# A change to a kernel

A Trainium2 kernel in raw Bass. Each change is traced through the code before it is run; then its result is given, and at the end why.

## The inputs

From the reference program:

~~~python
kernel_name = 'mk_audio_tower_d1_tok_aud1d768_r4_af593a'
~~~

The reference program's inputs, by name, type and shape:

~~~text
x: float32 [4, 120000]
L0_tok_cw0: float32 [128, 1, 10]
L0_tok_cb0: float32 [128]
L0_tok_gw0: float32 [128]
L0_tok_gb0: float32 [128]
L0_tok_cw1: float32 [128, 128, 3]
L0_tok_cb1: float32 [128]
L0_tok_gw1: float32 [128]
L0_tok_gb1: float32 [128]
L0_tok_cw2: float32 [128, 128, 3]
L0_tok_cb2: float32 [128]
L0_tok_gw2: float32 [128]
L0_tok_gb2: float32 [128]
L0_tok_cw3: float32 [128, 128, 3]
L0_tok_cb3: float32 [128]
L0_tok_gw3: float32 [128]
L0_tok_gb3: float32 [128]
L0_tok_cw4: float32 [128, 128, 3]
L0_tok_cb4: float32 [128]
L0_tok_gw4: float32 [128]
L0_tok_gb4: float32 [128]
L0_tok_cw5: float32 [128, 128, 2]
L0_tok_cb5: float32 [128]
L0_tok_gw5: float32 [128]
L0_tok_gb5: float32 [128]
L0_tok_pw: float32 [192, 128]
L0_tok_pb: float32 [192]
L0_attn_W_Q: float32 [12, 192, 64]
L0_attn_b_Q: float32 [12, 64]
L0_attn_W_K: float32 [12, 192, 64]
L0_attn_b_K: float32 [12, 64]
L0_attn_W_V: float32 [12, 192, 64]
L0_attn_b_V: float32 [12, 64]
L0_attn_W_O: float32 [12, 64, 192]
L0_attn_b_O: float32 [192]
L0_ffn_gate_w: float32 [192, 8]
L0_ffn_gate_b: float32 [8]
L0_ffn_w1: float32 [8, 192, 768]
L0_ffn_b1: float32 [8, 768]
L0_ffn_w2: float32 [8, 768, 192]
L0_ffn_b2: float32 [8, 192]
~~~

## The kernel

This version passes the check below. Parts that the changes do not touch are left out, as marked.

~~~python
from contextlib import ExitStack
import numpy as np
import concourse.bass as bass
from concourse import mybir
BATCH, SAMPLES = 4, 120000
COLS, PITCH = 125, 126
ROWS = [192, 96, 48, 24, 12, 6]
CONV_LAYERS, CH, GROUP = 6, 128, 4
TAPS0, STRIDE0 = 10, 5
PER_COL = SAMPLES // COLS
SUB, NBLK = 6, 32
WIN = STRIDE0 * (SUB - 1) + TAPS0
WSCALE = 64.0
BLK_STEP = SUB * STRIDE0
D, HEADS, DH, EXPERTS, FF = 192, 12, 64, 8, 768
D1 = D - 128
PAIRS = HEADS // 2
TOK = ROWS[5] * COLS
SEQ = TOK - 1
TT = -(-TOK // 128)
LASTM = TOK - 128 * (TT - 1)
# ... lines 22 to 32 left out
REGION = 3200
# ... lines 34 to 36 left out
LINE = 2 * PITCH
RING_ROWS = 48
PIECE = 8 * PITCH
# ... lines 40 to 50 stand in the diff
    out, r = [], 0
    while r < ROWS[layer]:
        c = 3 if layer == 5 else 2 if r < 4 and layer > 1 else 4
        out.append((r, c))
# ... lines 55 to 57 left out
NORM_CHUNKS = {1: [5, 4] + [8] * 10 + [7], 2: [5, 4] + [8] * 4 + [7], 3: [5, 4, 8, 7], 4: [6, 6], 5: [6]}
PIECES = 24
def chunk_rows(layer, c):
    first = sum(NORM_CHUNKS[layer][:c])
# ... lines 62 to 85 left out
    return [("conv", b, layer, n), ("ev", b, layer, n), ("bn", b, layer, n)]
def first_half(b):
# ... lines 88 to 96 stand in the diff
            if p == 0:
                out.append(("halo", b, 0))
    for t in range(20, len(CONVS[1])):
        out += conv_steps(b, 1, t)
    return out + group_steps(b, 1)
def second_half(b):
    out = []
    for layer in range(1, 5):
        n, held = 0, []
        for c in range(len(NORM_CHUNKS[layer])):
            out += [("norm", b, layer, c), ("hi", b, layer, c), (low_kind(b, layer, c), b, layer, c)]
            if c == 0:
                out.append(("halo", b, layer))
            have = sum(chunk_rows(layer, c)) - 1
            while n < len(CONVS[layer + 1]) and min(conv_needs(layer + 1, n), ROWS[layer] - 1) <= have:
                out.append(("conv", b, layer + 1, n))
                out += held
                held = [("ev", b, layer + 1, n), ("bn", b, layer + 1, n)]
                n += 1
        out += held
        assert n == len(CONVS[layer + 1])
        out += group_steps(b, layer + 1)
    out.append(("norm5", b))
    for n in range(3):
        out += [("emb", b, n), ("embc", b, n)]
    out += [("ln1", b), ("ln1p", b), ("xn1", b)]
    for a in range(3):
        out += [("xtr", b, a), ("xtrc_act" if a == 1 else "xtrc_dve", b, a)]
# ... lines 125 to 144 stand in the diff
    out = []
    if n + 1 < BATCH * PAIRS:
        out.append(("wsplit",) + pair(n + 1))
# ... lines 148 to 201 stand in the diff
        out += [("wo", b, n), ("woc", b, n)]
    out += [("ln2", b), ("ln2p", b), ("xn2", b)]
    for half in range(2):
        out += [("tr", b, 0, half), ("trc", b, 0, half), ("tr", b, 1, half), ("trc1", b, 1, half)]
    out += [("gate", b), ("gatec", b), ("rank", b), ("rankc", b), ("xrow", b)]
    return out + [("scat", b, t) for t in range(TT)]
EXPERT_STEPS = 4 * EXPERTS
def expert_step(k):
    out = [(f"lde{(k + 1) % 2}", k + 1)] if k + 1 < EXPERT_STEPS else []
    return [("ehi", k), ("elo", k)] + out
def pe_cost(step):
    kind = step[0]
# ... lines 214 to 230 stand in the diff
def units(steps):
    out = []
    for step in steps:
        if not out or pe_cost(step):
# ... lines 235 to 263 stand in the diff
            side += samples_steps(b + 1) + first_half(b + 1) + second_half(b + 1)
        else:
# ... lines 266 to 275 stand in the diff
    assert _step not in PLACE, _step
    _counts[_step[0]] = _counts.get(_step[0], 0) + 1
    PLACE[_step] = _counts[_step[0]]
def nth(*step):
    return PLACE[step]
# ... lines 281 to 291 stand in the diff
    after = kind in ("wo", "tr", "gate", "rank")
    return "P" if b == (BATCH - 1 if after else 0) else "T"
def emptied_by(step):
    kind = step[0]
# ... lines 296 to 300 left out
SLOT, TURN = {}, {}
def take_turns():
    used, holder = {}, {}
    for step in ORDER:
# ... lines 305 to 314 stand in the diff
        used[ring] = n + 1
        SLOT[step] = ring[n % len(ring)]
        TURN[step] = holder.get(SLOT[step])
        holder[SLOT[step]] = emptied_by(step)
take_turns()
STAGE_OF, STAGE_TURN = {}, {}
def stage_turns():
    taken = []
    for step in ORDER:
# ... lines 324 to 327 left out
        else:
            continue
        n = len(taken)
        STAGE_OF[b, layer, piece] = n % STAGES
# ... lines 332 to 338 stand in the diff
    out = []
    for engine in ("dve", "pool"):
        mine = [c for c in range(piece + 1) if low_engine(b, layer, c) == engine]
        if mine:
            out.append(("lo_" + engine, b, layer, mine[-1]))
    return out
def audio_tower(nc, ins, out):
# ... lines 346 to 351 left out
    with ctx:
        def sb(name, shape, dt=fp32):
            return ctx.enter_context(nc.sbuf_tensor(name, shape, dt))
        def sem(name):
            return ctx.enter_context(nc.semaphore(name))
        ident = sb("ident", [128, 128])
# ... lines 358 to 397 left out
        lnr = sb("lnr", [128, TT])
        lnv = sb("lnv", [128, TT])
# ... lines 400 to 405 stand in the diff
        best = sb("best", [128, TT])
        region_first = sb("region_first", [128, EXPERTS])
# ... lines 408 to 411 left out
        rank = sb("rank", [128, TT, EXPERTS])
# ... lines 413 to 420 left out
        COMMON = 2 * Y1
        AT_STAGE = COMMON + RING_ROWS * PITCH
# ... lines 423 to 430 stand in the diff
        def take(n):
            a = arena[:, cursor[0]:cursor[0] + n]
            cursor[0] += n
            return a
# ... lines 435 to 439 left out
        per_batch = []
        for par in range(2):
            at = par * Y1
            own = {}
            own["ys"] = {l: arena[:, at:at + (ROWS[l] + 1) * PITCH] for l in range(1, CONV_LAYERS)}
            own["hs"] = {l: as_lines(y) for l, y in own["ys"].items()}
            cursor[0] = at
            own["rows"] = take(TT * ROW).rearrange("p (t r) -> p t r", r=ROW)
# ... lines 448 to 455 stand in the diff
            own["xn_parts"] = take(TT * D).bitcast(fp16).rearrange("p (t a d) -> p t a d", t=TT, a=3)
            own["xnt0"], own["xnt1"] = take(TOK), take(TOK)
# ... lines 458 to 466 left out
        stacks = []
        for _ in range(2):
            stacks.append({"q": take(TOK).bitcast(fp16).rearrange("p (h t) -> p h t", h=2),
                           "k": take(TOK).bitcast(fp16).rearrange("p (h t) -> p h t", h=2),
                           "q_aug": take(TT * 128).bitcast(fp16).rearrange("p (h t) -> p h t", h=2),
                           "k_aug": take(TOK).bitcast(fp16).rearrange("p (h t) -> p h t", h=2)})
        full = take(TOK)
        q_parts = take(TOK).bitcast(fp16).rearrange("p (a t) -> p a t", a=2)
# ... lines 475 to 481 stand in the diff
        cw0pad = take(SUB * 3 * WIN // 2).bitcast(fp16).rearrange("p (m k) -> p m k", m=SUB)
        pwn = take(2 * CH).rearrange("p (a c) -> p a c", a=2)
# ... lines 484 to 517 left out
        ps = ctx.enter_context(nc.psum_tensor("ps", [128, 8 * 512], fp32))
        def bank(k):
            return ps[:, 512 * k:512 * k + 512]
        def slot(step):
            return bank(SLOT[step])
        S = {kind: sem(kind) for kind in dict.fromkeys(step[0] for step in ORDER)}
# ... lines 524 to 540 left out
        tail_cleared = sem("tail_cleared")
# ... lines 542 to 552 left out
        def done(step):
            return S[step[0]], nth(*step) * 16 * DMAS.get(step[0], 0) or nth(*step)
# ... lines 555 to 568 left out
        def _(sp):
# ... lines 570 to 613 left out
            def load_expert(k):
                e, part = divmod(k, 4)
# ... lines 616 to 627 left out
                else:
# ... lines 629 to 631 left out
                    for half in (slice(0, 64), slice(64, 128)):
                        sp.dma_start(halves[half, :, :], rows[half, :, :]).then_inc(loaded, 16)
# ... lines 634 to 654 left out
            sp.dma_start(wo, ins["L0_attn_W_O"].rearrange("(a h) m d -> (h m) a d", h=2)).then_inc(wo_loaded, 16)
            def clear_ends():
# ... lines 657 to 659 left out
                for e in range(EXPERTS):
                    end = sp.value_load(ends[0:1, e:e + 1], min_val=REGION * e, max_val=REGION * e + BATCH * SEQ)
                    sp.dma_start(slot_dram[bass.ds(end, 128), :], empty_slot).then_inc(slots_cleared, 16)
            for step in ORDER:
# ... lines 664 to 680 left out
                    load_expert(*args)
                elif kind == "scat" and args == (BATCH - 1, 0):
# ... lines 683 to 689 stand in the diff
                    sp.dma_start(w1_tail[D1:D1 + 2, :, :], b1_dram.rearrange("a (e f) -> a e f", e=EXPERTS)
                                 ).then_inc(experts_loaded, 16)
                    sp.dma_start(b2_tail[D1:D1 + 2, :, :], b2_dram.rearrange("a (e d) -> a e d", e=EXPERTS)
                                 ).then_inc(experts_loaded, 16)
            sp.wait_ge(*done(("scat", BATCH - 1, TT - 1)))
# ... lines 695 to 706 left out
        def _(pool):
# ... lines 708 to 718 left out
            const(g.affine_select(out=causal_b[:, :], in_=causal_b[:, :], compare_op=ALU.is_ge, fill=MASKED,
                                  base=0, pattern=[[-1, 128]], channel_multiplier=1))
            const(g.memset(group_avg[:, :], 1.0 / GROUP))
            const(g.affine_select(out=group_avg[:, :], in_=group_avg[:, :], compare_op=ALU.is_ge, fill=0.0,
                                  base=0, pattern=[[-GROUP, 128 // GROUP], [0, GROUP]], channel_multiplier=1))
            const(g.affine_select(out=group_avg[:, :], in_=group_avg[:, :], compare_op=ALU.is_ge, fill=0.0,
                                  base=GROUP - 1, pattern=[[GROUP, 128 // GROUP], [0, GROUP]],
# ... lines 726 to 743 left out
            def split_weights(b, p):
                pool.wait_ge(*done(("ldw", b, p)))
                if b or p:
                    pool.wait_ge(*done(("v",) + pair(PAIRS * b + p - 1) + (1,)))
# ... lines 748 to 751 left out
                g.tensor_tensor(wqkv1[:, :, :], wqkv1[:, :, :], times, ALU.mult).then_inc(wscaled, 1)
# ... lines 753 to 756 left out
            def split_heads(b, p, w):
                step = ("psplit", b, p, w)
                pool.wait_ge(*done(("pev", b, p, w, 1)))
                if b or p:
                    pool.wait_ge(*done(("stk0",) + pair(PAIRS * b + p - 1)))
                    pool.wait_ge(*done(("stk1",) + pair(PAIRS * b + p - 1)))
                once = ones_col[:, :].to_broadcast([128, TOK])
                parts = k_parts if w else q_parts
                g.tensor_tensor(parts[:, 0, :], full, once, ALU.mult).then_inc(psplit_high, 1)
                pool.wait_ge(psplit_high, nth(*step))
                g.tensor_tensor(parts[:, 1, :], full, parts[:, 0, :], ALU.subtract).then_inc(S["psplit"], 1)
            for step in ORDER:
                kind, args = step[0], step[1:]
                if kind == "lo_pool":
                    b, layer, piece = args
                    src, high, low = piece_view(b, layer, piece)
                    pool.wait_ge(*done(("hi",) + args))
                    g.tensor_tensor(low, src, high, ALU.subtract).then_inc(S["lo_pool"], 1)
# ... lines 775 to 784 left out
                elif kind == "scat":
# ... lines 786 to 788 left out
                    pool.indirect_dma_start(out=slot_dram,
                                            out_offset=bass.IndirectOffsetOnAxis(ap=slots[0:rows, t:t + 1], axis=0),
# ... lines 791 to 797 stand in the diff
                    moe = [0]
                    def moe_const(ins_):
# ... lines 800 to 823 left out
        def _(act):
            a = nc.scalar
            act.wait_ge(setup_full, 6)
            src = bank(2).bitcast(fp16)[0:3 * WIN, 0:SUB * CH].rearrange("p (m c) -> p m c", m=SUB)
            a.activation(cw0f[:, :], bank(3)[0:TAPS0, 0:CH], ACT.Copy)
            a.activation(cw0t[:, :, :], src, ACT.Copy).then_inc(setup_act, 1)
            act.wait_ge(setup_full, 7)
            a.activation(pwt[:, :], bank(4)[:, 0:D], ACT.Copy).then_inc(setup_act, 1)
            act.wait_ge(params_loaded, 16 * n_dmas[params_loaded])
            for step in ORDER:
                kind, args = step[0], step[1:]
                if kind == "gelu0":
# ... lines 836 to 840 left out
                    act.wait_ge(*done(("conv0",) + args))
                    half = 4 * PITCH
                    a.activation(stages[:, STAGE_OF[b, 0, piece], half * k:half * k + half],
                                 slot(("conv0",) + args)[:, 0:half], ACT.Gelu_apprx_tanh,
                                 bias=affine[:, b % 2, 0, 1:2], scale=affine[:, b % 2, 0, 0:1]
                                 ).then_inc(S["gelu0"], 1)
                elif kind == "norm":
# ... lines 848 to 852 left out
                    first, rows = chunk_rows(layer, c)
                    src = per_batch[b % 2]["ys"][layer][:, first * PITCH:(first + rows) * PITCH]
                    a.activation(stages[:, STAGE_OF[b, layer, c], 0:rows * PITCH], src, ACT.Gelu_apprx_tanh,
                                 bias=affine[:, b % 2, layer, 1:2], scale=affine[:, b % 2, layer, 0:1]
                                 ).then_inc(S["norm"], 1)
# ... lines 858 to 871 left out
                elif kind == "norm5":
                    (b,) = args
                    act.wait_ge(*done(("gaff2", b, 5)))
                    src = per_batch[b % 2]["ys"][5][:, 0:ROWS[5] * PITCH].rearrange("p (r c) -> p r c", c=PITCH)
                    a.activation(per_batch[b % 2]["h5t"].rearrange("p (c r) -> p r c", r=ROWS[5]), src[:, :, 0:COLS],
                                 ACT.Gelu_apprx_tanh, bias=affine[:, b % 2, 5, 1:2], scale=affine[:, b % 2, 5, 0:1]
                                 ).then_inc(S["norm5"], 1)
                elif kind == "xtrc_act":
                    b, n = args
                    act.wait_ge(*done(("xtr", b, n)))
                    a.activation(per_batch[b % 2]["xt_parts"][:, n, :], slot(("xtr", b, n)).bitcast(fp16)[:, 0:TOK],
                                 ACT.Copy).then_inc(S[kind], 1)
                elif kind == "pev":
                    b, p, w, half = args
                    act.wait_ge(*done(("proj",) + args))
# ... lines 887 to 889 left out
                    a.activation(full[:, half * HALF:half * HALF + HALF], slot(("proj",) + args)[:, 0:HALF],
                                 ACT.Identity, bias=bqkv[:, w, p:p + 1], scale=(1.0 if w else SCALE) / WSCALE
                                 ).then_inc(S["pev"], 1)
                elif kind == "vc":
# ... lines 894 to 908 stand in the diff
                    if (b, p, h) != (0, 0, 0):
                        act.wait_ge(*done(("md0", b, p) if h else ("md1",) + pair(PAIRS * b + p - 1)))
                    a.activation(mrow[0:2 * TT, 0:128], slot(("mt",) + args).bitcast(fp16)[0:2 * TT, 0:128], ACT.Copy
                                 ).then_inc(S["mc"], 1)
# ... lines 913 to 927 stand in the diff
                    n = min(3 * 128, TOK - 3 * 128 * half)
                    a.activation(per_batch[b % 2]["xnt1"][0:D1, 3 * 128 * half:3 * 128 * half + n],
                                 slot(("tr",) + args)[0:D1, 0:n], ACT.Copy).then_inc(S["trc1"], 1)
                elif kind == "ehi":
                    (k,) = args
                    e, part = divmod(k, 4)
                    act.wait_ge(*done((f"lde{k % 2}", k)))
                    if part < 2:
                        dst = (w1_hi0 if part == 0 else w1_rest)[:, e, :]
                        a.activation(dst, raw[k % 2], ACT.Copy, scale=WSCALE).then_inc(S["ehi"], 1)
                    else:
                        if k < 4:
                            act.wait_ge(*done(("xn1", BATCH - 1)))
                        c = FC // 2 * (part - 2)
                        a.activation(w2[:, e, c:c + FC // 2, 0, :],
                                     raw[k % 2][:, 0:W2H].rearrange("p (c d) -> p c d", d=D), ACT.Copy, scale=WSCALE
                                     ).then_inc(S["ehi"], 1)
            def take_hidden(j):
# ... lines 946 to 948 left out
                src = ps[:, 1024 * (1 + j % 2):1024 * (1 + j % 2) + FF]
                a.activation(hid[j % 2], src, ACT.Gelu, scale=1.0 / WSCALE).then_inc(hid_taken, 1)
            def take_hidt(j):
# ... lines 952 to 954 left out
                a.activation(hidt[j % 2][:, 0, :, :], ps[:, 512 * 6:512 * 6 + FF].rearrange("p (c t) -> p c t", c=FC),
                             ACT.Copy).then_inc(hidt_high, 1)
            act.wait_ge(*done(("gatec", BATCH - 1)))
# ... lines 958 to 963 left out
        def _(dve):
# ... lines 965 to 994 left out
            for l in range(1, CONV_LAYERS):
                taps = 2 if l == 5 else 3
                dve.wait_ge(setup_full, l)
                src = bank((l - 1) % 2)[:, 0:taps * CH].rearrange("p (k c) -> p k c", k=taps)
# ... lines 999 to 1109 left out
            for step in ORDER:
# ... lines 1111 to 1119 left out
                elif kind == "xtc":
# ... lines 1121 to 1124 left out
                    src = slot(("xt",) + args).bitcast(fp16)[0:3 * WIN, 0:8 * PITCH]
                    v.tensor_copy(xt[:, 8 * i:8 * i + 8, :].rearrange("p n c -> p (n c)"), src).then_inc(S["xtc"], 1)
                elif kind in ("gramc", "tapsc"):
                    of = (kind[:4],) + args
# ... lines 1129 to 1140 left out
                elif kind == "hi":
                    b, layer, piece = args
                    src, high, low = piece_view(b, layer, piece)
# ... lines 1144 to 1149 left out
                    else:
                        dve.wait_ge(*done(("norm", b, layer, piece)))
                    v.tensor_copy(high, src).then_inc(S["hi"], 1)
                elif kind == "lo_dve":
                    b, layer, piece = args
                    src, high, low = piece_view(b, layer, piece)
                    dve.wait_ge(*done(("hi",) + args))
                    v.tensor_tensor(low, src, high, ALU.subtract).then_inc(S["lo_dve"], 1)
                elif kind == "halo":
# ... lines 1159 to 1161 left out
                    dve.wait_ge(*done(("hi", b, layer, 0)))
                    if layer:
                        rows = per_batch[b % 2]["hs"][layer]
                        end = rows[:, ROWS[layer], :]
                    else:
                        rows, end = ring, halo0[:, 0, :]
                    first = rows[:, 0:2, :].rearrange("p r c -> p (r c)")[:, 1:1 + LINE]
                    v.tensor_copy(end, first).then_inc(S["halo"], 1)
                elif kind == "bn":
                    row_stats(*args)
                elif kind == "embc":
                    b, part = args
# ... lines 1174 to 1188 left out
                elif kind == "xtrc_dve":
                    b, n = args
                    dve.wait_ge(*done(("xtr", b, n)))
                    v.tensor_copy(per_batch[b % 2]["xt_parts"][:, n, :], slot(("xtr", b, n)).bitcast(fp16)[:, 0:TOK]
                                  ).then_inc(S[kind], 1)
                elif kind == "ready":
# ... lines 1195 to 1201 stand in the diff
                        m = tile_rows(i)
                        v.tensor_tensor(h[0:m, i, :], h[0:m, i, :], bo_b[0:m, :], ALU.add)
                elif kind == "mx":
                    b, p, h, c = args
                    i, lo, hi = S1_CHUNKS[c]
                    m = tile_rows(i)
                    dve.wait_ge(*done(("s1",) + args))
                    v.reduce_max(smax[0:m, h, c:c + 1], slot(("s1",) + args)[0:m, 0:hi - lo], AX.X
                                 ).then_inc(S["mx"], 1)
                elif kind == "mp":
                    b, p, h = args
                    dve.wait_ge(*done(("mx", b, p, h, N_S1 - 1)))
                    if (b, p, h) != (0, 0, 0):
                        dve.wait_ge(*done(("mt", b, p, 0) if h else ("mt",) + pair(PAIRS * b + p - 1) + (1,)))
                    v.tensor_scalar(top[:, 0:4], smax[:, h, 0:4], -1.0 / MAX_SCALE, None, ALU.mult)
                    chain(v.tensor_tensor(smax[:, h, 4:6], smax[:, h, 4:6], smax[:, h, 6:8], ALU.max))
                    chain(v.tensor_scalar(top[:, 4:6], smax[:, h, 4:6], -1.0 / MAX_SCALE, None, ALU.mult))
# ... lines 1219 to 1237 stand in the diff
                    h = per_batch[b % 2]["h"]
                    take_token_rows(b, ("wo", b, part), lambda i, k, m: h[0:m, i, :] if k == 1 else h[:, i:i + 2, :],
# ... lines 1240 to 1244 left out
                elif kind == "trc":
                    b, _, half = args
                    dve.wait_ge(*done(("tr",) + args))
                    n = min(3 * 128, TOK - 3 * 128 * half)
                    v.tensor_copy(per_batch[b % 2]["xnt0"][:, 3 * 128 * half:3 * 128 * half + n],
                                  slot(("tr",) + args)[:, 0:n]).then_inc(S["trc"], 1)
                elif kind == "gatec":
                    (b,) = args
                    of = ("gate", b)
                    dve.wait_ge(*done(of))
                    src = slot(of)[:, 0:TT * EXPERTS].rearrange("p (t e) -> p t e", e=EXPERTS)
# ... lines 1256 to 1270 left out
                elif kind == "rankc":
                    (b,) = args
                    of = ("rank", b)
                    dve.wait_ge(*done(of))
# ... lines 1275 to 1305 left out
                elif kind == "elo":
                    (k,) = args
                    e, part = divmod(k, 4)
# ... lines 1309 to 1369 left out
        def _(pe):
# ... lines 1371 to 1435 left out
            for step in ORDER:
# ... lines 1437 to 1499 left out
                elif kind == "proj":
                    b, p, w, half = args
# ... lines 1502 to 1508 left out
                elif kind == "v":
                    b, p, half = args
                    pe.wait_ge(*done(("wsplit", b, p)))
                    for i in range(3):
                        m = tile_rows(3 * half + i)
                        first = 128 * (3 * half + i)
# ... lines 1515 to 1518 left out
                elif kind == "s1":
                    b, p, h, c = args
                    i, lo, hi = S1_CHUNKS[c]
# ... lines 1522 to 1525 left out
                    mine = slice(128 * i, 128 * i + m)
# ... lines 1527 to 1534 left out
                elif kind == "mt":
                    b, p, h = args
                    pe.wait_ge(*done(("mp",) + args))
                    last = t.transpose(slot(step).bitcast(fp16)[0:2 * TT, 0:128],
                                       mparts[:, :, :].rearrange("p a t -> p (a t)"), ident_h[:, :])
                elif kind == "s2":
                    b, p, h, c = args
                    j, lo, hi = S2_CHUNKS[c]
                    m = tile_rows(j)
                    st = stacks[p % 2]
                    if c == 0:
                        pe.wait_ge(*done((f"md{h}", b, p)))
                    mine = slice(128 * j, 128 * j + m)
                    dst = slot(step)[0:m, 0:hi - lo]
                    diagonal = lo == 128 * j
                    t.matmul(dst, st["k"][:, h, mine], st["q"][:, h, lo:hi], start=True, stop=False)
                    last = t.matmul(dst, st["k_aug"][:, h, mine], st["q_aug"][:, h, lo:hi], start=False,
                                    stop=not diagonal)
# ... lines 1553 to 1573 stand in the diff
                        for p in range(PAIRS):
                            last = t.matmul(slot(step)[0:m, k * D:(k + 1) * D],
                                            per_batch[b % 2]["zt"][:, p, 128 * i:128 * i + m], wo[:, p, :],
                                            start=p == 0, stop=p == PAIRS - 1)
                elif kind == "tr":
                    b, part, half = args
# ... lines 1580 to 1588 left out
                elif kind == "gate":
# ... lines 1590 to 1592 left out
                    for i in range(TT):
                        m = tile_rows(i)
                        dst = slot(step)[0:m, EXPERTS * i:EXPERTS * (i + 1)]
                        mine = slice(128 * i, 128 * i + m)
# ... lines 1597 to 1616 left out
            def make_hidden(j, e):
# ... lines 1618 to 1621 left out
                for lo in range(0, FF, 512):
                    hi = min(lo + 512, FF)
# ... lines 1624 to 1674 left out
    arrays, args = {}, {}
# ... lines 1676 to 1678 left out
        args[name] = nc.dram_tensor(f"in_{name}", a.shape, mybir.dt.from_np(a.dtype), kind="ExternalInput").ap()
# ... lines 1680 to 1683 left out
~~~

## The check

Each version is built for the chip and then run in the instruction-level simulator with its race detector on. The run must end, and the outputs must be finite and agree with the reference within bounds. A version can fail by a data race, a semaphore race, a deadlock, NaN or inf, wrong values, a read of memory that it has not written, or a refusal by the build. The simulator fills memory that was never written with NaN and refuses most reads of bytes that still belong to an earlier tile. The race detector takes semaphore waits and drains, with what follows from them, as order. Queue order serves between TensorE's matmuls and transposes, except in the row-tile case below; on another engine it does not order a compute instruction's write after an earlier compute instruction's read, whatever the distance. It also counts as data races, when nothing orders them, two engines on one PSUM bank and 32-partition quadrant, reads included; two matmuls from different row tiles of one tiling mode into one bank and quadrant; and two Pool instructions in which different Q7 cores both read or both write the same 16 partitions, the cores being counted from each operand's start partition. A wait on an engine's compute instruction covers its earlier compute instructions. Most reads of SBUF or PSUM bytes last written under another tensor's name are refused, padding included.

## Change 1, to the kernel above

~~~diff
--- before.py
+++ after.py
@@ -40,11 +40,12 @@
 STAGES = 3
 ROW_BUFS, X_BUFS = 6, 3
 SPLIT_AT = 512
-P_BUFS = 3
 S1_CHUNKS = [(i, 0, min(128 * (i + 1), SPLIT_AT)) for i in range(TT)] + [(4, SPLIT_AT, 640), (5, SPLIT_AT, TOK)]
-S2_CHUNKS = ([(j, 128 * j, SPLIT_AT) for j in range(4)] + [(j, max(SPLIT_AT, 128 * j), TOK) for j in range(TT)])
+S2_CHUNKS = [(0, 0, 512), (0, 512, TOK), (1, 128, 640), (1, 640, TOK)] + [(j, 128 * j, TOK) for j in range(2, TT)]
 N_S1, N_S2 = len(S1_CHUNKS), len(S2_CHUNKS)
-SLOTS = 2 * N_S2
+LAST_CHUNK = [1, 3, 4, 5, 6, 7]
+ZC = DH + 1
+HEADS_ALL = BATCH * HEADS
 def tile_rows(i):
     return LASTM if i == TT - 1 else 128
 def convs_of(layer):
@@ -88,9 +89,10 @@
     out = []
     for j in range(8):
         for i in range(3):
+            for k in range(2):
+                out += [("conv0", b, 3 * j + i, k), ("gelu0", b, 3 * j + i, k)]
+        for i in range(3):
             p, t = 3 * j + i, 3 * j - 4 + i
-            for k in range(2):
-                out += [("conv0", b, p, k), ("gelu0", b, p, k)]
             if t >= 0 and j:
                 out += conv_steps(b, 1, t)
             out += [("hi", b, 0, p), (low_kind(b, 0, p), b, 0, p)]
@@ -125,20 +127,20 @@
     return out + [("ready", b)]
 def pair(n):
     return divmod(n, PAIRS)
+def head(k):
+    n, h = divmod(k, 2)
+    return pair(n) + (h,)
 def project(n, part):
     w, half = divmod(part, 2)
     step = pair(n) + (w, half)
     return [("proj",) + step, ("pev",) + step] + ([("psplit",) + pair(n) + (w,)] if half else [])
 def values(n, half):
     return [("v",) + pair(n) + (half,), ("vc",) + pair(n) + (half,)]
-def scores(n, h, first, end):
-    out = []
-    for c in range(first, end):
-        out += [("s1",) + pair(n) + (h, c), ("mx",) + pair(n) + (h, c)]
-    return out
-def max_column(n, h):
-    own = pair(n) + (h,)
-    return [("mt",) + own, ("mc",) + own, (f"md{h}",) + pair(n)]
+def scores(k, c):
+    return [("s1",) + head(k) + (c,), ("mx",) + head(k) + (c,)]
+def max_column(k):
+    b, p, h = head(k)
+    return [("mt", b, p, h), ("mc", b, p, h), (f"md{h}", b, p)]
 def stacked(n):
     return [("stk0",) + pair(n), ("stk1",) + pair(n)]
 def next_weights(n):
@@ -148,54 +150,50 @@
     if n + 2 < BATCH * PAIRS:
         out.append(("ldw",) + pair(n + 2))
     return out
-def first_pair():
+def z_across(n):
+    out = []
+    for half in range(2):
+        out += [("zt",) + pair(n) + (half,), ("ztev",) + pair(n) + (half,)]
+    return out
+def first_head():
     out = []
     for part in range(4):
         out += project(0, part)
     out += stacked(0) + values(0, 0) + values(0, 1) + next_weights(0)
-    for h in range(2):
-        out += scores(0, h, 0, N_S1) + [("mp", 0, 0, h)] + max_column(0, h)
+    for c in range(N_S1):
+        out += scores(0, c)
+    return out + [("mp",) + head(0)] + max_column(0)
+def burst(k):
+    out, nxt = [], k // 2 + 1
+    for c in range(N_S2):
+        out += [("s2",) + head(k) + (c,), ("ex",) + head(k) + (c,)]
+        if k + 1 < HEADS_ALL:
+            if k % 2 == 0:
+                if c < 4:
+                    out += scores(k + 1, 2 * c) + scores(k + 1, 2 * c + 1)
+                elif nxt < BATCH * PAIRS:
+                    out += project(nxt, c - 4)
+            else:
+                out += scores(k + 1, c)
+    if k % 2 == 0 and nxt < BATCH * PAIRS:
+        out += stacked(nxt)
     return out
-def z_steps(g):
-    n, s = divmod(g, SLOTS)
-    h, c = divmod(s, N_S2)
-    step = pair(n) + (h, c)
-    return [("z",) + step] + ([("zr",) + pair(n) + (h, c // 4 - c // 8)] if c in (3, N_S2 - 1) else [])
-def z_taken(g):
-    n, s = divmod(g, SLOTS)
-    h, c = divmod(s, N_S2)
-    return [("zev",) + pair(n) + (h, c // 4 - c // 8)] if c in (3, N_S2 - 1) else []
-def pair_steps(n):
-    out, nxt = [], n + 1
-    for s in range(SLOTS):
-        h, c = divmod(s, N_S2)
-        g = SLOTS * n + s
-        out += [("s2",) + pair(n) + (h, c), ("ex",) + pair(n) + (h, c)]
-        if nxt < BATCH * PAIRS:
-            if s < 4:
-                out += project(nxt, s)
-            elif s < 6:
-                out += (stacked(nxt) if s == 4 else []) + values(nxt, s - 4) + (next_weights(nxt) if s == 5 else [])
-            elif 9 <= s < 13:
-                out += scores(nxt, 0, 2 * (s - 9), 2 * (s - 9) + 2)
-            elif 14 <= s < 18:
-                out += scores(nxt, 1, 2 * (s - 14), 2 * (s - 14) + 2)
-            if s == 13:
-                out.append(("mp",) + pair(nxt) + (0,))
-            if s == 18:
-                out.append(("mp",) + pair(nxt) + (1,))
-            if s == 14:
-                out += max_column(nxt, 0)
-            if s == 19:
-                out += max_column(nxt, 1)
-        if g >= 2 and g - 2 >= SLOTS * (n - 1):
-            out += z_steps(g - 2)
-        if g >= 3:
-            out += z_taken(g - 3)
+def rest(k):
+    out, nxt = [], k // 2 + 1
+    for j in range(TT):
+        out += [("z",) + head(k) + (j,)]
+        if j == 0 and k + 1 < HEADS_ALL:
+            out.append(("mp",) + head(k + 1))
+        if j == 1 and k + 1 < HEADS_ALL:
+            out += max_column(k + 1)
+        if j == 2 and k % 2 == 0 and k:
+            out += z_across(k // 2 - 1)
+        if j in (3, 4) and k % 2 == 0 and nxt < BATCH * PAIRS:
+            out += values(nxt, j - 3)
+    out += [("zr",) + head(k), ("zev",) + head(k)]
+    if k % 2 == 0:
+        out += next_weights(nxt)
     return out
-def last_z(n):
-    g = SLOTS * (n + 1)
-    return z_steps(g - 2) + z_taken(g - 3) + z_steps(g - 1) + z_taken(g - 2) + z_taken(g - 1)
 def post(b):
     out = []
     for n in range(3):
@@ -214,17 +212,19 @@
     if kind == "conv":
         r, c = CONVS[step[2]][step[3]]
         return c * PITCH * (6 if step[2] == 5 else 9) / 2400
-    if kind in ("s1", "s2", "z"):
+    if kind in ("s1", "s2"):
         tile, lo, hi = (S1_CHUNKS if kind == "s1" else S2_CHUNKS)[step[4]]
-        return (hi - lo) * (4 if kind == "z" else 2) / 2400 + 0.05
+        return (hi - lo) * 2 / 2400 + 0.05
+    if kind == "z":
+        return (TT - step[4]) * 0.224 + (0.17 if step[4] == 0 else 0.0)
     return {"conv0": 0.22, "xt": 0.5, "gram": 7.5, "taps": 1.5, "chan": 0.2, "gmm": 0.1, "emb": 1.3, "xtr": 0.4,
-            "wo": 4.0, "tr": 0.4, "gate": 0.8, "rank": 0.2, "proj": 0.85, "v": 0.9, "mt": 0.1, "ehi": 2.0}.get(kind, 0.0)
+            "wo": 4.0, "tr": 0.4, "gate": 0.8, "rank": 0.2, "proj": 0.85, "v": 0.9, "mt": 0.1, "zt": 0.35, "ehi": 2.0}.get(kind, 0.0)
 def lag_of(step):
     kind = step[0]
     if kind == "conv" and step[2] > 1 and step[3] == 0:
         return 6.0
-    if kind == "conv0" and step[2:] == (0, 0):
-        return 4.0
+    if kind == "conv0":
+        return 4.0 if step[2:] == (0, 0) else 0.4
     if step[0] in ("emb", "wo", "tr", "xtr") and not any(step[2:]):
         return {"emb": 4.0, "wo": 4.0, "tr": 6.0, "xtr": 6.0}[kind]
     return {"taps": 1.0, "chan": 1.0, "gmm": 3.0, "gate": 1.0, "rank": 3.0}.get(kind, 0.0)
@@ -235,29 +235,32 @@
             out.append([])
         out[-1].append(step)
     return out
-def merged(main, side, after):
-    main, side = units(main), units(side)
-    total_main = sum(pe_cost(u[0]) for u in main)
+def merged(heads, side):
+    main = [(u, first, k) for k in heads for first, part in ((True, burst(k)), (False, rest(k))) for u in units(part)]
+    side = units(side)
+    total_main = sum(pe_cost(u[0]) for u, _, _ in main)
     total_side = sum(pe_cost(u[0]) + lag_of(u[0]) for u in side)
-    out, now, last, done_main, done_side, k = [], 0.0, 0.0, 0.0, 0.0, 0
-    for unit in main:
+    out, now, last, done_main, done_side, n = [], 0.0, 0.0, 0.0, 0.0, 0
+    for unit, in_burst, k in main:
         out += unit
         now += pe_cost(unit[0])
         done_main += pe_cost(unit[0])
-        if after and after not in out:
-            continue
-        while k < len(side) and now >= last + lag_of(side[k][0]) and done_side * total_main <= done_main * total_side:
-            out += side[k]
-            now += pe_cost(side[k][0])
-            done_side += pe_cost(side[k][0]) + lag_of(side[k][0])
+        while n < len(side) and now >= last + lag_of(side[n][0]) and done_side * total_main <= done_main * total_side:
+            if in_burst and any(step[0] in ("gelu0", "norm", "norm5") for step in side[n]):
+                break
+            if side[n][0][0] == "wo" and ("ztev",) + pair(k // 2 - 1) + (1,) not in out:
+                break
+            out += side[n]
+            now += pe_cost(side[n][0])
+            done_side += pe_cost(side[n][0]) + lag_of(side[n][0])
             last = now
-            k += 1
-    for unit in side[k:]:
+            n += 1
+    for unit in side[n:]:
         out += unit
     return out
 def program_order():
     out = samples_steps(0) + [("ldw", 0, 0), ("wsplit", 0, 0), ("ldw", 0, 1), ("biases",)]
-    out += first_half(0) + second_half(0) + first_pair()
+    out += first_half(0) + second_half(0) + first_head()
     for b in range(BATCH):
         side = post(b - 1) if b else []
         if b + 1 < BATCH:
@@ -266,10 +269,12 @@
             side.append(("lde0", 0))
             for k in range(EXPERT_STEPS):
                 side += expert_step(k)
-        heads = [pair_steps(PAIRS * b + p) for p in range(PAIRS)]
-        after = ("zev", b - 1, PAIRS - 1, 1, 1) if b else None
-        out += merged(sum(heads[:-1], []), side, after) + heads[-1]
-    return out + last_z(BATCH * PAIRS - 1) + post(BATCH - 1)
+        heads = range(HEADS * b, HEADS * b + HEADS)
+        with_side = HEADS - 2 if b + 1 < BATCH else HEADS
+        out += merged(heads[:with_side], side)
+        for k in heads[with_side:]:
+            out += burst(k) + rest(k)
+    return out + z_across(BATCH * PAIRS - 1) + post(BATCH - 1)
 ORDER = program_order()
 PLACE, _counts = {}, {}
 for _step in ORDER:
@@ -281,11 +286,11 @@
 PE_KINDS = {
     "conv0": "gelu0", "conv": "ev", "xt": "xtc", "gram": "gramc", "taps": "tapsc", "chan": "chanc", "gmm": "gaff",
     "emb": "embc", "xtr": None, "wo": "woc", "tr": None, "gate": "gatec", "rank": "rankc", "proj": "pev", "v": "vc",
-    "mt": "mc", "s1": "mx", "s2": "ex", "z": None}
+    "mt": "mc", "zt": "ztev", "s1": "mx", "s2": "ex", "z": None}
 RINGS = {"P": tuple(range(8)), "A": (0, 1), "E": (2, 3), "T": (6, 7)}
 def ring_of(step):
     kind, b = step[0], step[1]
-    if kind in ("proj", "v", "mt", "s1"):
+    if kind in ("proj", "v", "mt", "zt", "s1"):
         return "A"
     if kind == "s2":
         return "E"
@@ -305,10 +310,10 @@
         if step[0] not in PE_KINDS:
             continue
         if step[0] == "z":
-            b, p, h, c = step[1:]
-            SLOT[step] = 4 + (c >= 4)
-            TURN[step] = holder.get(SLOT[step]) if c in (0, 4) else None
-            holder[SLOT[step]] = ("zev", b, p, h, int(c >= 4))
+            b, p, h, j = step[1:]
+            SLOT[step] = 4 + h
+            TURN[step] = holder.get(SLOT[step]) if j == 0 else None
+            holder[SLOT[step]] = ("zev", b, p, h)
             continue
         ring = RINGS[ring_of(step)]
         n = used.get(ring, 0)
@@ -332,7 +337,6 @@
         STAGE_TURN[step] = taken[n - STAGES] if n >= STAGES else None
         taken.append((low_kind(b, layer, piece), b, layer, piece))
 stage_turns()
-S2_NO = {step: n for n, step in enumerate(s for s in ORDER if s[0] == "s2")}
 DMAS = {"ldx": 2, "ldw": 9, "stk0": 7, "stk1": 7, "md0": 2, "md1": 2, "scat": 1, "ste0": 1, "ste1": 1, "lde0": 2,
         "lde1": 2}
 def lows_before(b, layer, piece):
@@ -400,6 +404,7 @@
         neg_half = sb("neg_half", [128, TT])
         smax = sb("smax", [128, 2, N_S1])
         top = sb("top", [128, TT])
+        rinv = sb("rinv", [128, 2, TT])
         mparts = sb("mparts", [128, 2, TT], fp16)
         logits = sb("logits", [128, TT, EXPERTS])
         pick = sb("pick", [128, TT, EXPERTS])
@@ -423,8 +428,9 @@
         AT_HALO = AT_STAGE + STAGES * PIECE
         AT_HEADS = COMMON + EXPERTS * FC * D
         assert AT_HALO + PITCH <= AT_HEADS
-        VC = 3 * DH
-        HEAD_WORDS = 2 * (3 * TOK + TT * 128) + 3 * TOK + PAIRS * D + 64 + TOK
+        VC = 2 * ZC
+        LAST_TILES = sum(TOK - 128 * j for j in (4, 5))
+        HEAD_WORDS = 2 * (3 * TOK + TT * 128) + 3 * TOK + PAIRS * D + 64 + TT * 128 + LAST_TILES
         ARENA = AT_HEADS + HEAD_WORDS
         arena = sb("arena", [128, ARENA])
         cursor = [0]
@@ -448,8 +454,8 @@
             zt_at = cursor[0]
             own["zt"] = take(PAIRS * TT * 128).rearrange("p (a t) -> p a t", a=PAIRS)
             own["xt_parts"] = take(3 * TOK // 2).bitcast(fp16).rearrange("p (a t) -> p a t", a=3)
-            own["vt"] = [take(TT * VC).rearrange("p (t c) -> p t c", c=VC) for _ in range(2)]
-            own["pt"] = [take(SPLIT_AT) for _ in range(P_BUFS)]
+            own["vt"] = [take(TT * VC).rearrange("p (t h c) -> p t h c", h=2, c=ZC) for _ in range(2)]
+            own["pt"] = [take(TOK - 128 * j) for j in range(4)]
             assert cursor[0] <= at + Y1
             cursor[0] = zt_at
             own["xn"] = take(TT * D).rearrange("p (t d) -> p t d", d=D)
@@ -475,7 +481,10 @@
         k_parts = take(TOK).bitcast(fp16).rearrange("p (a t) -> p a t", a=2)
         wo = take(PAIRS * D).rearrange("p (a d) -> p a d", a=PAIRS)
         mrow = take(64).bitcast(fp16)
-        rinv = take(TOK)
+        z = take(TT * 128).rearrange("p (t c) -> p t c", c=128)
+        last_tiles = [take(TOK - 128 * j) for j in (4, 5)]
+        for own in per_batch:
+            own["pt"] += last_tiles
         assert cursor[0] <= ARENA, (cursor[0], ARENA)
         cursor[0] = 0
         cwn = [None] + [take((2 if l == 5 else 3) * CH) for l in range(1, CONV_LAYERS)]
@@ -683,7 +692,7 @@
                     clear_ends()
                 elif kind == "wo" and args == (BATCH - 1, 0):
                     sp.wait_ge(*done(("elo", EXPERT_STEPS - 1)))
-                    sp.wait_ge(*done(("s2", BATCH - 1, PAIRS - 1, 1, N_S2 - 1)))
+                    sp.wait_ge(*done(("z", BATCH - 1, PAIRS - 1, 1, TT - 1)))
                     sp.dma_start(w1_tail[0:D1, :, :], w1_rest[0:D1, :, :]).then_inc(experts_loaded, 16)
                     sp.wait_ge(tail_cleared, 2)
                     sp.wait_ge(biases_stored, 64)
@@ -791,7 +800,7 @@
                                             in_=per_batch[b % 2]["rows"][0:rows, t, :], in_offset=None
                                             ).then_inc(S["scat"], 16)
                 elif kind == "wo" and args == (BATCH - 1, 0):
-                    pool.wait_ge(*done(("s2", BATCH - 1, PAIRS - 1, 1, N_S2 - 1)))
+                    pool.wait_ge(*done(("z", BATCH - 1, PAIRS - 1, 1, TT - 1)))
                     g.memset(w1_tail[D1:128, :, :], 0.0).then_inc(tail_cleared, 1)
                     pool.wait_ge(tail_cleared, 1)
                     g.memset(b2_tail[:, :, :], 0.0).then_inc(tail_cleared, 1)
@@ -894,15 +903,13 @@
                     b, p, half = args
                     act.wait_ge(*done(("v",) + args))
                     if p >= 2:
-                        act.wait_ge(*done(("z", b, p - 2, 1, N_S2 - 1)))
+                        act.wait_ge(*done(("z", b, p - 2, 1, TT - 1)))
                     else:
                         act.wait_ge(*done(("ready", b)))
                     src = slot(("v",) + args)[:, 0:3 * 128].rearrange("p (t h c) -> p t h c", t=3, h=2)
                     own = per_batch[b % 2]["vt"][p % 2]
-                    for h in range(2):
-                        last = a.activation(own[:, 3 * half:3 * half + 3, 2 * DH * h:2 * DH * h + DH], src[:, :, h, :],
-                                            ACT.Copy, scale=1.0 / WSCALE)
-                    last.then_inc(S["vc"], 1)
+                    a.activation(own[:, 3 * half:3 * half + 3, :, 0:DH], src, ACT.Copy, scale=1.0 / WSCALE
+                                 ).then_inc(S["vc"], 1)
                 elif kind == "mc":
                     b, p, h = args
                     act.wait_ge(*done(("mt",) + args))
@@ -913,15 +920,20 @@
                 elif kind == "ex":
                     b, p, h, c = args
                     j, lo, hi = S2_CHUNKS[c]
-                    n = S2_NO[("s2",) + args]
-                    if n >= P_BUFS:
-                        act.wait_ge(S["z"], n - P_BUFS + 1)
+                    if b or p or h:
+                        act.wait_ge(*done(("z",) + head(HEADS * b + 2 * p + h - 1) + (j,)))
                     if (p, h, c) == (0, 0, 0):
                         act.wait_ge(*done(("ready", b)))
                     act.wait_ge(*done(("s2",) + args))
                     m = tile_rows(j)
-                    a.activation(per_batch[b % 2]["pt"][n % P_BUFS][0:m, 0:hi - lo], slot(("s2",) + args)[0:m, 0:hi - lo],
-                                 ACT.Exp).then_inc(S["ex"], 1)
+                    a.activation(per_batch[b % 2]["pt"][j][0:m, lo - 128 * j:hi - 128 * j],
+                                 slot(("s2",) + args)[0:m, 0:hi - lo], ACT.Exp).then_inc(S["ex"], 1)
+                elif kind == "ztev":
+                    b, p, half = args
+                    act.wait_ge(*done(("zt",) + args))
+                    n = min(3 * 128, TOK - 3 * 128 * half)
+                    a.activation(per_batch[b % 2]["zt"][:, p, 3 * 128 * half:3 * 128 * half + n],
+                                 slot(("zt",) + args)[:, 0:n], ACT.Copy).then_inc(S["ztev"], 1)
                 elif kind == "trc1":
                     b, _, half = args
                     act.wait_ge(*done(("tr",) + args))
@@ -1195,7 +1207,7 @@
                     (b,) = args
                     dve.wait_ge(*done(("xn1", b)))
                     for value in per_batch[b % 2]["vt"]:
-                        last = v.memset(value[:, :, DH:2 * DH], 1.0)
+                        last = v.memset(value[:, :, :, DH:ZC], 1.0)
                     last.then_inc(S["ready"], 1)
                     h = per_batch[b % 2]["h"]
                     for i in range(TT):
@@ -1219,19 +1231,21 @@
                     chain(v.tensor_copy(mparts[:, 0, :], top[:, :]))
                     v.tensor_tensor(mparts[:, 1, :], top[:, :], mparts[:, 0, :], ALU.subtract).then_inc(S["mp"], 1)
                 elif kind == "zr":
-                    b, p, h, part = args
-                    of = ("z", b, p, h, N_S2 - 1 if part else 3)
-                    dve.wait_ge(*done(of))
-                    lo, hi = (SPLIT_AT, TOK) if part else (0, SPLIT_AT)
-                    sums, mine = slice(DH - DH * h, 2 * DH - DH * h), slice(DH * h, DH * h + DH)
-                    v.reciprocal(rinv[mine, lo:hi], slot(of)[sums, 0:hi - lo]).then_inc(S["zr"], 1)
+                    b, p, h = args
+                    dve.wait_ge(*done(("z", b, p, h, TT - 1)))
+                    src = bank(4 + h)[:, 0:TT * ZC].rearrange("p (t c) -> p t c", c=ZC)
+                    v.reciprocal(rinv[:, h, 0:TT - 1], src[:, 0:TT - 1, DH])
+                    v.reciprocal(rinv[0:LASTM, h, TT - 1:TT], src[0:LASTM, TT - 1, DH:ZC]).then_inc(S["zr"], 1)
                 elif kind == "zev":
-                    b, p, h, part = args
-                    of = ("z", b, p, h, N_S2 - 1 if part else 3)
+                    b, p, h = args
                     dve.wait_ge(*done(("zr",) + args))
-                    lo, hi = (SPLIT_AT, TOK) if part else (0, SPLIT_AT)
-                    mine = slice(DH * h, DH * h + DH)
-                    v.tensor_tensor(per_batch[b % 2]["zt"][mine, p, lo:hi], slot(of)[mine, 0:hi - lo], rinv[mine, lo:hi],
+                    if h == 0 and (b or p):
+                        dve.wait_ge(*done(("zt",) + pair(PAIRS * b + p - 1) + (1,)))
+                    src = bank(4 + h)[:, 0:TT * ZC].rearrange("p (t c) -> p t c", c=ZC)
+                    mine = z[:, :, DH * h:DH * h + DH]
+                    v.tensor_tensor(mine[:, 0:TT - 1, :], src[:, 0:TT - 1, 0:DH],
+                                    rinv[:, h, 0:TT - 1].unsqueeze(2).to_broadcast([128, TT - 1, DH]), ALU.mult)
+                    v.tensor_scalar(mine[0:LASTM, TT - 1, :], src[0:LASTM, TT - 1, 0:DH], rinv[0:LASTM, h, TT - 1:TT], None,
                                     ALU.mult).then_inc(S["zev"], 1)
                 elif kind == "woc":
                     b, part = args
@@ -1553,21 +1567,28 @@
                     if diagonal:
                         last = t.matmul(dst[:, 0:m], causal_b[0:m, 0:m], ident_b[0:m, 0:m], start=False, stop=True)
                 elif kind == "z":
-                    b, p, h, c = args
-                    j, lo, hi = S2_CHUNKS[c]
-                    m = tile_rows(j)
-                    if (h, c) == (0, 0):
+                    b, p, h, j = args
+                    kk = tile_rows(j)
+                    if (h, j) == (0, 0):
                         pe.wait_ge(*done(("vc", b, p, 1)))
-                    pe.wait_ge(*done(("ex",) + args))
-                    base = SPLIT_AT if c >= 4 else 0
-                    n = S2_NO[("s2",) + args]
-                    last = t.matmul(slot(step)[:, lo - base:hi - base],
-                                    per_batch[b % 2]["vt"][p % 2][0:m, j, DH * h:DH * h + 2 * DH],
-                                    per_batch[b % 2]["pt"][n % P_BUFS][0:m, 0:hi - lo], start=c in (0, 4),
-                                    stop=c in (3, N_S2 - 1))
+                    if j == 0:
+                        t.matmul(slot(step)[:, 0:TT * ZC], stacks[0]["q_aug"][96:128, 0, 0:128],
+                                 stacks[0]["k_aug"][96:128, 0, 0:TT * ZC], start=True, stop=False)
+                    pe.wait_ge(*done(("ex", b, p, h, LAST_CHUNK[j])))
+                    for i in range(j, TT):
+                        m = tile_rows(i)
+                        at = 128 * (i - j)
+                        last = t.matmul(slot(step)[0:m, ZC * i:ZC * i + ZC], per_batch[b % 2]["pt"][j][0:kk, at:at + m],
+                                        per_batch[b % 2]["vt"][p % 2][0:kk, j, h, :], start=False, stop=j == i == TT - 1)
+                elif kind == "zt":
+                    b, p, half = args
+                    pe.wait_ge(*done(("zev", b, p, 1)))
+                    for k in range(3):
+                        m = tile_rows(3 * half + k)
+                        last = t.transpose(slot(step)[:, 128 * k:128 * k + m], z[0:m, 3 * half + k, :], ident[0:m, 0:m])
                 elif kind == "wo":
                     b, n = args
-                    pe.wait_ge(*done(("zev", b, PAIRS - 1, 1, 1)))
+                    pe.wait_ge(*done(("ztev", b, PAIRS - 1, 1)))
                     for k in range(2):
                         i = 2 * n + k
                         m = tile_rows(i)
~~~

### Trace

1. Hunks in order.
 - Constants: `S2_CHUNKS` is recut; `LAST_CHUNK`, `ZC`, `HEADS_ALL` are new; `P_BUFS` and `SLOTS` go.
 - `first_half`: six conv0/gelu0 steps run before three hi/low groups (stages, conv0 banks).
 - Step generators: `burst`, `rest` and `z_across` replace the pair schedule.
 - `pe_cost`, `lag_of`, `merged`, `program_order`: costs and merge order.
 - `PE_KINDS`, `ring_of`, `take_turns`: `zt` in banks 0/1, z in bank 4+h.
 - `rinv` is a small tensor; `vt`, `pt`, `z` and `last_tiles` are re-laid in the arena.
 - SP and Pool: the tail waits move from s2 to z.
 - ACT: `vc` is one instruction, `ex` uses per-tile buffers, `ztev` is new.
 - DVE: `ready`, `zr`, `zev`.
 - PE: z is transposed in role with a zeroing matmul, `zt` is new, `wo` waits on `ztev`.

2. Chunks. TOK=750, TT=6, LASTM=110. Widths are 512, 238, 512, 110, 494, 366, 238, 110, so N_S2=8 and none exceeds one bank. The last chunk of each tile is 1,3,4,5,6,7, equal to `LAST_CHUNK`. `diagonal = lo == 128 * j` holds once per tile (chunks 0,2,4,5,6,7), so the mask is added once. N_S1 is 6+2=8.

3. Stages in `first_half`. Could three gelu pieces ahead overrun STAGES=3? At j=1, pieces 3,4,5 take slots 0,1,2 and `taken[n - STAGES]` names the lows of pieces 0,1,2, all emitted at j=0. At j=7, pieces 21 to 23 wait for 18 to 20. Each wait points back in ORDER. conv steps keep their place before the hi of the same p, so ring order is unchanged. The exact stage-taking line is left out; at most three pieces are outstanding whichever half takes the stage.

4. Is each step emitted once, before its users? burst(0) emits scores(1,0..7) in pairs for c<4, then project(1,0..3), then stacked(1). rest(0) emits z j=0, mp(1), z j=1, max_column(1), and so on, with values(1,0) and values(1,1) at j=3,4, then next_weights(1), which gives wsplit 2 and ldw 3. wsplit 2 waits on v of pair 1, already emitted. burst(1) emits scores(2,0..7), which need stk0 of pair 1, also earlier. At k=46, nxt=24 stops projections and scores(47) still come. At k=47 nothing follows. Every mp comes after its eight mx.

5. Batch crossing. `with_side` is 10, so side work for b+1, `ready` included, is flushed before head 12b+10, whose burst projects pair 6(b+1). Can `wo` of b-1 precede its `ztev`? `wo` waits `ztev(b-1,5,1)`, emitted in rest(12b) after z j=2. The merge breaks on `("ztev",) + pair(k // 2 - 1) + (1,) not in out`; for k=12b and 12b+1 that is pair 6b-1, exactly it. Later k values ask for more, and the final flush comes after ten heads. For b=0 the side has no `wo`. The last pair gets `z_across(23)` before post(3).

6. Deadlock. The printed new waits include: ex on z of head k-1; zev with h=0 on zt of the previous pair (emitted at j=2 of the same rest, before zev); zt on zev h=1; vc on z of p-2; z on ex; ztev on zt; zr on z j=5; wo on ztev; the SP and Pool tail waits on the last z. All point to earlier steps of ORDER, and each engine walks ORDER. Ring A takers are each followed by their emptier, so the printed waits form no cycle.

7. Probabilities. Tile j holds 750-128j columns. `ex` writes `lo - 128 * j:hi - 128 * j`: j=0 gives 0:512 and 512:750; j=1 gives 0:512 and 512:622; j=5 gives 0:110. z reads `at:at + m`, at=128(i-j): for j=0, i=5 it is 640:750; for j=3, i=5 it is 256:366, the end of its 366 columns. `LAST_CHUNK[j]` also covers ACT's earlier chunk. Overwrite is held by the wait on z of the previous head, same j, across batches too, which protects the shared tiles 4 and 5. The first ex of a batch waits `ready`.

8. Values. `vt` is [128,6,2,65]. `vc` writes [128,3,2,64], the shape of src; the memset fills column 64 under `ready`, which vc waits on for p<2, and z waits vc. For p=2, vc waits the last z of pair 0. z contracts kk=110 rows at j=5, so rows 110:128 of that tile are never used. Column 64 sums the probabilities, the needed denominator.

9. Accumulation in one bank. Six output regions of 65 columns make 390 of 512. Does one clear of bits spoil another region? Only the zeroing matmul has `start=True`; it covers 128 partitions and 390 columns, so it sets every bit. The later ones have `start=False`. The Trainium skill's page on PSUM says such a write adds where the bit is set, so all 21 products accumulate.

10. Is the zeroing product zero? It multiplies `q_aug[96:128, 0, 0:128]` by `k_aug[96:128, 0, 0:390]`. The setup of those rows is left out. The s2 lines already contract all 128 partitions of both, so the rows were written. With DH=64 one part fills 64 rows and the maximum has two fp16 parts, which suggests rows 96:128 are padding; the printed lines do not prove it. The DMAs of stk and md would then touch other partitions. K=32 starting at 96 is one of the row positions the skill's TensorE page allows. The following matmuls contract 128 or 110 rows, a different tiling mode, so no two row tiles of one mode meet in bank 4 or 5.

11. Bank turns. z takes bank 4+h at j=0 after `holder`, the zev of the same h one pair earlier. That inc is on DVE's second instruction and covers the first. `zr` waits z j=5. In post(3), P steps find ("zev",3,5,h) as holder of banks 4 and 5. `zt` fills 384 or 366 columns, and its bank is released by ztev.

12. DVE hazards. `zev` waits `zr`, covering both reciprocals. The next zr of that h waits a z whose j=0 waited on this zev, so the `rinv` rewrite is ordered. z columns are rewritten by zev h=0 only after `zt(...,1)`; h=1 follows that wait on DVE. Shapes are [128,5,64] and [110,64] with a [110,1] scalar. One tensor input is PSUM and the other SBUF, legal. `smax` reuse: mx waits s1, PE issued it after mt, and mt waited mp.

13. zt. Transposes read z[0:m], written by zev: 128 rows for tiles 0 to 4 and 110 for tile 5. Output columns end at 366, just what `ztev` copies. wo waits the last ztev, and ACT order with that wait covers earlier pairs. The old xn bytes under `zt` were consumed by xn1, and `xn_parts` by xtr, which waits xn1 and is earlier on PE than any zt step of the same batch.

14. Space and the tail. Per batch, vt+pt go from 2304+1536=3840 to 1560+2232=3792 words, so `assert cursor[0] <= at + Y1` holds. HEAD_WORDS is 6036+2250+1152+64+768+348=10618 and the takes match it; growth is 366 words plus 48 bytes for rinv, and the whole total cannot be formed. z starts where the old rinv started, and rinv was live past the old s2 tail wait, so the tail buffers had to spare its start; their exact place is left out. The new wait on the last z also covers the zeroing reads of the stacks.

15. Weighing. No printed line yields a fault. The riskiest new access is the zeroing matmul on rows 96:128 of the aug tensors: that they were written rests on the full-partition s2 matmul `st["k_aug"][:, h, mine], st["q_aug"][:, h, lo:hi]`, while their zero product is inferred. Next is the single set of `pt` tiles, closed by the per-tile wait of `ex`. The forecast is that the version passes, with wrong values from the aug rows or an unseen overlap as the remaining risk.

Verdict before the run: it passes the check (chance of passing: 80 in 100).

### Result

The version passed the check. It also gave the right result on a Trainium2 chip.

## Why change 1 passed

A near version failed with a data race:

~~~text
RaceCondition: Single-core race (core 0)
WRITE(arena) without proper synchronization with prior op READ(arena) which is PE instruction #7456, but this WRITE is only synchronized with PE instructions through #7455.
Prior Instruction I-20511 :  PE Matmult wait:S[zev]>=46 out=[dt.float32@ps_set+2560:[[4096, 128], [1, 390]]] in=[dt.float16@arena_set+8573232:[[88556, 32], [1, 390]], dt.float16@arena_set+8571696:[[88556, 32], [1, 128]]] start_tensor_calc=True stop_tensor_calc=False tile_size=(32, 128) tile_position=(96, 0) 
Current Instruction I-2661 :  PL Memset wait:S[s2]>=384 out=[dt.float16@arena_set+5734904:[[88556, 64], [1, 6144]]] mode=Const constant=0  update:S[tail_cleared]++1
~~~

From that version to this one:

~~~diff
--- before.py
+++ after.py
@@ -693,5 +693,5 @@
                 elif kind == "wo" and args == (BATCH - 1, 0):
                     sp.wait_ge(*done(("elo", EXPERT_STEPS - 1)))
-                    sp.wait_ge(*done(("s2", BATCH - 1, PAIRS - 1, 1, N_S2 - 1)))
+                    sp.wait_ge(*done(("z", BATCH - 1, PAIRS - 1, 1, TT - 1)))
                     sp.dma_start(w1_tail[0:D1, :, :], w1_rest[0:D1, :, :]).then_inc(experts_loaded, 16)
                     sp.wait_ge(tail_cleared, 2)
@@ -801,5 +801,5 @@
                                             ).then_inc(S["scat"], 16)
                 elif kind == "wo" and args == (BATCH - 1, 0):
-                    pool.wait_ge(*done(("s2", BATCH - 1, PAIRS - 1, 1, N_S2 - 1)))
+                    pool.wait_ge(*done(("z", BATCH - 1, PAIRS - 1, 1, TT - 1)))
                     g.memset(w1_tail[D1:128, :, :], 0.0).then_inc(tail_cleared, 1)
                     pool.wait_ge(tail_cleared, 1)
~~~

The easiest break was the end of the last head. The new z step at j=0 clears its bank with a matmul that reads `stacks[0]["q_aug"][96:128, 0, 0:128]` and `stacks[0]["k_aug"][96:128, 0, 0:TT * ZC]`. These stack reads come after the head's last s2.

Pool later clears `w1_tail[D1:128, :, :]`. In the message's fp16 offsets, the memset covers 67320 to 73464 of each row on partitions 64 to 127. The two reads lie at 70320 to 70448 and 71856 to 72246 on partitions 96 to 127, so both are inside it.

The near version waited for `S[s2]>=384`, which is 48 heads times 8 chunks. That reaches PE #7455; the clearing matmul is #7456, writing bank 5 (offset 2560). The message names exactly this pair.

This version has Pool wait on `done(("z", BATCH - 1, PAIRS - 1, 1, TT - 1))`, the 288th z step. The clearing matmul precedes it on PE. The deciding rule is the check's own: a wait on an engine's compute instruction covers its earlier compute instructions, and the overwrite must be ordered after the read. The near version on a chip: not run.

The trace in hindsight. The forecast was right. Step 14 decided it: "The new wait on the last z also covers the zeroing reads of the stacks". Step 15 ranked the zeroing matmul as the riskiest access, but for whether its rows were written and gave zero, and did not return to the order of its reads against the tail overwrite.

Step 5 is false in "the final flush comes after ten heads": `wo` is side work for b=1 to 3, and for b=3 `with_side` is `HEADS`, so that flush comes after twelve. The conclusion stands, since `ztev` of the previous batch's last pair is already out.

Steps 3, 10 and 14 rested partly on left-out lines: stage taking, the zero contents of the aug rows, and the tail layout. The pass and the right chip result settle the aug rows' zero product; the message's offsets place the tail over the first stack.

To carry over. When a change adds a late read of an old buffer, such as a clearing matmul fed from it, find every later overwrite of those bytes and check that its wait reaches the new read, not only the previous last reader.
